# A change to a kernel

A Trainium2 kernel in raw Bass. Each change is traced through the code before it is run; then its result is given, and at the end why.

## The inputs

From the reference program:

~~~python
kernel_name = 'mk_adj_resnorm_d2_adj_r2_705a81'
~~~

The reference program's inputs, by name, type and shape:

~~~text
x: float32 [16, 512, 256]
adj: float32 [512, 512]
L0_gnn_weight: float32 [256, 256]
L0_gnn_bias: float32 [256]
L1_gnn_w_qkv: float32 [256, 768]
L1_gnn_w_proj: float32 [256, 256]
L1_gnn_b_proj: float32 [256]
L1_gnn_ln_gamma: float32 [256]
L1_gnn_ln_beta: float32 [256]
~~~

## The kernel

This version passes the check below. Parts that the changes do not touch are left out, as marked.

~~~python
import concourse.bass as bass
from concourse import mybir
from contextlib import ExitStack
def gcn_attention_resnorm_kernel(nc: bass.Bass, x, adj, w_gcn, b_gcn, w_qkv, w_proj, b_proj, ln_gamma, ln_beta, out):
    f32, f32r, bf16 = mybir.dt.float32, mybir.dt.float32r, mybir.dt.bfloat16
    ALU, ACT, AX = mybir.AluOpType, mybir.ActivationFunctionType, mybir.AxisListType
    B, N, D = x.shape
    P = 128
    T = N // P
    C = D // P
    HD = 32
    G = C
    J = P // HD
    H = G * J
    SCALE = float(HD) ** -0.5
    EPS = 1e-5
    NEG = -1e30
    KS = 3 * HD
    KC = KS + 2
    SLOTS = 16
    QUAD = J * T
    TILES = G * QUAD
    UNITS = TILES // 2
    ST_BANKS = 3
    MS_RING, PT_RING = 4, 4
    LN1_STEPS, LN2_STEPS = 12, 32
    LOADS = 3 * 16
    x_v = x.rearrange("b (t p) i -> b p t i", p=P)
    out_v = out.rearrange("b (t p) i -> b p t i", p=P)
    def minus(b, k):
        return b - k if isinstance(b, int) else (b[0], b[1] - k)
    def live(b):
        return not isinstance(b, int) or 0 <= b < B
    def parity(b):
        return (b if isinstance(b, int) else b[1]) % 2
    def index(b):
        return b if isinstance(b, int) else b[0] * 2 + b[1]
    def upto(per, b, k):
        return per * b + k if isinstance(b, int) else b[0] * (2 * per) + (per * b[1] + k)
    def clipped(per, b, k):
        return min(upto(per, b, k), per * B) if isinstance(b, int) else upto(per, b, k)
    def upto_parity(per, b, k):
        return per * (b // 2) + k if isinstance(b, int) else b[0] * per + (per * (b[1] // 2) + k)
    def wait(eng, sem, value):
        if not isinstance(value, int) or value > 0:
            eng.wait_ge(sem, value)
    with ExitStack() as ctx:
        def sb(name, shape, dt=f32):
            return ctx.enter_context(nc.sbuf_tensor(name, shape, dt))
        def sem(name):
            return ctx.enter_context(nc.semaphore(name))
        at_hi, at_lo = (sb(f"at_{p}", [P, T, N], f32r) for p in ("hi", "lo"))
        negmask = sb("negmask", [P, T, N], bf16)
        negmask_t = sb("negmask_t", [P, T, N], bf16)
        ident_b = sb("ident_b", [P, P], bf16)
        wg_hi, wg_lo = (sb(f"wg_{p}", [P, C, D], f32r) for p in ("hi", "lo"))
        wq_hi, wq_lo = (sb(f"wq_{p}", [P, C, 3 * D], f32r) for p in ("hi", "lo"))
        wp_hi, wp_lo = (sb(f"wp_{p}", [P, C, D], f32r) for p in ("hi", "lo"))
        ident = sb("ident", [P, P])
        gamma, beta = sb("gamma", [P, D]), sb("beta", [P, D])
        bias_g, bias_p = sb("bias_g", [P, D]), sb("bias_p", [P, D])
        x_raw = sb("x_raw", [P, 2, D])
        x_hi, x_lo = (sb(f"x_{p}", [P, T, D], f32r) for p in ("hi", "lo"))
        xb = sb("xb", [P, T, D])
        z_hi, z_lo = (sb(f"z_{p}", [P, C, N], f32r) for p in ("hi", "lo"))
        yt_hi, yt_lo = (sb(f"yt_{p}", [P, C, N], f32r) for p in ("hi", "lo"))
        y = sb("y", [P, 2, T, D])
        yb = sb("yb", [P, 2, T, D])
        stage_hi, stage_lo = (sb(f"stage_{p}", [P, 2, N], f32r) for p in ("hi", "lo"))
        q_stack, k_stack = ([sb(f"{n}_stack{p}", [P, H, N], f32r) for p in range(2)] for n in "qk")
        v = sb("v", [P, 2, T, D])
        neg_s = sb("neg_s", [P, MS_RING, N])
        pt = sb("pt", [P, PT_RING, 2, N])
        ot_hi, ot_lo = (sb(f"ot_{p}", [P, G, N], f32r) for p in ("hi", "lo"))
        o = sb("o", [P, T, D])
        neg_max = sb("neg_max", [P, 2, TILES])
        sums, ln_sums = sb("sums", [P, TILES]), sb("ln_sums", [P, TILES])
        c_col = sb("c_col", [P, QUAD])
        c_parts = sb("c_parts", [P, G, 2, QUAD], f32r)
        c_rows = sb("c_rows", [2 * QUAD, P], f32r)
        stats = [sb(f"stats{n}", [P, T, 6]) for n in range(3)]
        mean_var = [sb(f"mean_var{n}", [P, T, 2]) for n in range(3)]
        var_eps, root, rstd = ([sb(f"{s}{n}", [P, T]) for n in range(3)] for s in ("var_eps", "root", "rstd"))
        adj_raw = pt[:, 0:2, :, :].rearrange("p a b n -> p (a b) n")
        wq_raw = y[:, :, :, :].rearrange("p a t d -> p (a t d)")[:, 0:C * 3 * D].rearrange("p (c d) -> p c d", c=C)
        yb_flat = yb[:, :, :, :].rearrange("p a t d -> p (a t) d")
        wg_raw, wp_raw = yb_flat[:, 0:C, :], yb_flat[:, C:2 * C, :]
        d_inv = sb("d_inv", [P, T])
        deg, deg_pos, deg_root = (sums[:, n * T:(n + 1) * T] for n in range(3))
        ps = ctx.enter_context(nc.psum_tensor("ps", [P, 8, N], f32))
        ST, SA, AV, MISC = 0, 3, 5, 6
        w_loaded, x_loaded, stored = (sem(n) for n in ("w_loaded", "x_loaded", "stored"))
        x_late = sem("x_late")
        adj_loaded = [sem(f"adj_loaded{h}") for h in range(2)]
        q_loaded, k_loaded = ([[sem(f"{n}_loaded{p}{g}") for g in range(G)] for p in range(2)] for n in "qk")
        c_loaded = [sem(f"c_loaded{g}") for g in range(G)]
        ident_made, ones_made, deg_step, root_made = (sem(n) for n in ("ident_made", "ones_made", "deg_step", "root_made"))
        adj_t_made, at_hi_set, at_set, consts_made = (
            sem(n) for n in ("adj_t_made", "at_hi_set", "at_set", "consts_made"))
        w_hi_set, w_lo_set = sem("w_hi_set"), sem("w_lo_set")
        z_sum, gcn_sum, yt_made, qk_sum, v_sum, proj_sum = (
            sem(n) for n in ("z_sum", "gcn_sum", "yt_made", "qk_sum", "v_sum", "proj_sum"))
        sa_made, ct_made, st_made, av_made = (sem(n) for n in ("sa_made", "ct_made", "st_made", "av_made"))
        z_hi_set, r_set, yt_hi_set, qk_hi_set, v_set, o_set = (
            sem(n) for n in ("z_hi_set", "r_set", "yt_hi_set", "qk_hi_set", "v_set", "o_set"))
        row_exp, ln_sum_set, p_exp, ot_hi_set = (
            sem(n) for n in ("row_exp", "ln_sum_set", "p_exp", "ot_hi_set"))
        ln1_root, ln2_root = sem("ln1_root"), sem("ln2_root")
        x_hi_set, x_split, z_lo_set, yt_lo_set, qk_lo_set, ot_lo_set = (
            sem(n) for n in ("x_hi_set", "x_split", "z_lo_set", "yt_lo_set", "qk_lo_set", "ot_lo_set"))
        row_max, c_step, c_rows_set, ln1_step, y_set, ln2_step, res_set = (
            sem(n) for n in ("row_max", "c_step", "c_rows_set", "ln1_step", "y_set", "ln2_step", "res_set"))
        yb_set, xb_set, yo_set = sem("yb_set"), sem("xb_set"), sem("yo_set")
        block = ctx.enter_context(nc.Block())
        def run(eng, step):
            for i in range(-2, B + 2):
                step(i)
        def filling(i):
            return i == -1
        def x_tiles(b, h):
            return o[:, 2:4, :] if b == 0 and h == 1 else x_raw[:, :, :]
        def x_ready(b, h):
            return (x_late, 16) if b == 0 and h == 1 else (x_loaded, 16 * h + 16 if b == 0 else upto(32, b, 16 * h))
        def first_step(i):
            return isinstance(i, int) and i == -2
        def ahead(eng, value):
            return value if isinstance(value, int) else eng.to_reg(value)
        def score_tile(k):
            return k // QUAD, k % QUAD // J, k % J
        def column(k):
            g, t, j = score_tile(k)
            return g * QUAD + j * T + t
        def misc_bank(number):
            return MISC + number % 2
        def st_bank(u, n):
            turn = 2 * u + n
            return ST + turn % ST_BANKS, max(h for h in range(turn - 2 * ST_BANKS, turn)
                                             if h % (2 * UNITS) % ST_BANKS == turn % ST_BANKS)
        def unit_of_slot(i, s):
            return (i, s - 12) if s >= 12 else (minus(i, 1), s + 4)
        def by_head(w):
            return w[:, :, 0:2 * D].rearrange("p c (g j d) -> p c g d j", j=J, d=HD)
        def as_stacked(w):
            return w[:, :, 0:2 * D].rearrange("p c (g d j) -> p c g d j", j=J, d=HD)
        weights = [(wg_hi[:, :, :], wg_lo[:, :, :], wg_raw)] + [(as_stacked(wq_hi)[:, c, g], as_stacked(wq_lo)[:, c, g], by_head(wq_raw)[:, c, g])
                   for c in range(C) for g in range(2 * G)] + [
                   (wq_hi[:, :, 2 * D:], wq_lo[:, :, 2 * D:], wq_raw[:, :, 2 * D:]),
                   (wp_hi[:, :, :], wp_lo[:, :, :], wp_raw)]
        @block.sync
        def _(sp):
            for h in range(2):
                tiles = slice(2 * h, 2 * h + 2)
                sp.dma_start(adj_raw[:, tiles, :], adj.rearrange("(t p) m -> p t m", p=P)[:, tiles, :]).then_inc(adj_loaded[h], 16)
            sp.dma_start(x_raw[:, :, :], x_v[0][:, 0:2, :]).then_inc(x_loaded, 16)
            sp.dma_start(o[:, 2:4, :], x_v[0][:, 2:4, :]).then_inc(x_late, 16)
            sp.dma_start(wg_raw, w_gcn.rearrange("(c p) d -> p c d", p=P)).then_inc(w_loaded, 16)
            sp.dma_start(wp_raw, w_proj.rearrange("(c p) d -> p c d", p=P)).then_inc(w_loaded, 16)
            sp.dma_start(wq_raw, w_qkv.rearrange("(c p) d -> p c d", p=P)).then_inc(w_loaded, 16)
            for tile, row in ((bias_g, b_gcn), (bias_p, b_proj), (gamma, ln_gamma), (beta, ln_beta)):
                sp.dma_start(tile[:, :], row.partition_broadcast(P)).then_inc(w_loaded, 16)
            def load_x(b, h):
                if live(b):
                    free, biased = ahead(sp, upto(T, b, 2 * h)), ahead(sp, upto(2, b, h))
                    wait(sp, x_split, free)
                    wait(sp, xb_set, biased)
                    sp.dma_start(x_raw[:, :, :], x_v[index(b)][:, 2 * h:2 * h + 2, :]).then_inc(x_loaded, 16)
            def load_c(b, g):
                if live(b):
                    sp.wait_ge(c_rows_set, upto(G, b, g + 1))
                    for n in range(2):
                        row = q_stack[parity(b)][KS + n:KS + n + 1, g * J:(g + 1) * J, :]
                        sp.dma_start(row.rearrange("o j (t p) -> o (j t) p", p=P).bitcast(f32),
                                     c_rows[n * QUAD:(n + 1) * QUAD, :].bitcast(f32)).then_inc(c_loaded[g], 16)
            def load_stack(b, g, which):
                if live(b):
                    split = ahead(sp, upto(2 * G, b, 2 * g + which + 1))
                    free = ahead(sp, upto(2 * UNITS, minus(b, 2), (g + 1) * 2 * UNITS // G))
                    sp.wait_ge(qk_lo_set, split)
                    wait(sp, st_made, free)
                    stack = (q_stack, k_stack)[which][parity(b)]
                    done = (q_loaded, k_loaded)[which][parity(b)][g]
                    parts = ((stage_hi, stage_lo, stage_hi), (stage_hi, stage_hi, stage_lo))[which]
# ... lines 183 to 185 left out
            def store(b):
                if live(b):
                    given = ahead(sp, upto(T, b, T))
                    sp.wait_ge(res_set, given)
                    sp.dma_start(out_v[index(b)], o[:, :, :]).then_inc(stored, 16)
            def step(i):
                if i != 0:
                    load_stack(i, 1, 1)
                if not first_step(i):
                    load_x(minus(i, -2), 0)
                if i == 0:
                    load_stack(0, 1, 0)
                load_c(minus(i, 1), 1)
                if not first_step(i):
                    load_x(minus(i, -2), 1)
                if i == 0:
                    load_stack(0, 1, 1)
                load_stack(minus(i, -1), 0, 0)
                load_stack(minus(i, -1), 0, 1)
                load_c(i, 0)
                if not filling(i):
                    load_stack(minus(i, -1), 1, 0)
                store(minus(i, 2))
            run(sp, step)
            sp.wait_ge(stored, 16 * B)
        @block.tensor
        def _(pe):
            def split_sum(dst, pairs):
                terms = [(a, b) for (ah, al), (bh, bl) in pairs for a, b in ((ah, bh), (al, bh), (ah, bl))]
                for n, (a, b) in enumerate(terms):
                    last = nc.tensor.matmul(dst, a, b, start=n == 0, stop=n == len(terms) - 1)
                return last
            pe.wait_ge(ident_made, 2)
            for h in range(2):
                pe.wait_ge(adj_loaded[h], 16)
                for m in range(T):
                    for t in range(2 * h, 2 * h + 2):
                        last = nc.tensor.transpose(ps[:, m, t * P:(t + 1) * P], adj_raw[:, t, m * P:(m + 1) * P], ident[:, :])
                    if h == 1:
                        last.then_inc(adj_t_made, 1)
            pe.wait_ge(ones_made, 2)
            def aggregate(b, c, half):
                if live(b):
                    if half == 0:
                        wait(pe, qk_lo_set, upto(2 * G, minus(b, 1), c + 1))
                    pe.wait_ge(at_set, 2 * half + 2)
                    pe.wait_ge(x_split, upto(T, b, 2 * half + 2))
                    cols = slice(c * P, (c + 1) * P)
                    terms = [(p, q) for t in (2 * half, 2 * half + 1)
                             for p, q in ((x_hi[:, t, cols], at_hi[:, t, :]), (x_lo[:, t, cols], at_hi[:, t, :]),
                                          (x_hi[:, t, cols], at_lo[:, t, :]))]
                    for n, (p, q) in enumerate(terms):
                        last = nc.tensor.matmul(ps[:, misc_bank(c), :], p, q, start=half == 0 and n == 0,
                                                stop=half == 1 and n == len(terms) - 1)
                    if half == 1:
                        last.then_inc(z_sum, 1)
            def gcn(b, t):
                if live(b):
                    h, n = t // 2, t % 2
                    if n == 0:
                        pe.wait_ge(w_lo_set, len(weights))
                        pe.wait_ge(z_lo_set, upto(C, b, C))
                        if h == 1 and b != 1:
                            wait(pe, qk_lo_set, upto(2 * G, minus(b, 1), 3))
                    rows, dst = slice(t * P, (t + 1) * P), ps[:, misc_bank(1 - h), n * D:(n + 1) * D]
                    last = split_sum(dst, [((z_hi[:, c, rows], z_lo[:, c, rows]), (wg_hi[:, c, :], wg_lo[:, c, :]))
                                           for c in range(C)])
                    if n == 1:
                        last.then_inc(gcn_sum, 1)
            def transpose_y(b, c):
                if live(b):
                    if b == 1:
                        pe.wait_ge(qk_lo_set, upto(2 * G, 0, 2 * G))
                    wait(pe, v_set, upto(2, minus(b, 1), c + 1))
                    wait(pe, o_set, upto(2, minus(b, 3), c + 1))
                    pe.wait_ge(y_set, upto(T, b, T))
                    for t in range(T):
                        last = nc.tensor.transpose(ps[:, misc_bank(c), t * P:(t + 1) * P],
                                                   y[:, parity(b), t, c * P:(c + 1) * P], ident[:, :])
                    last.then_inc(yt_made, 1)
            def queries_keys(b, g, which):
                if live(b):
                    if g == 0 and which == 0:
                        pe.wait_ge(yt_lo_set, upto(C, b, C))
                    if g and b == 0:
                        pe.wait_ge(v_set, which + 1)
                    elif g:
                        pe.wait_ge(qk_lo_set, upto(2 * G, b, which + 1))
                        pe.wait_ge(z_lo_set, clipped(C, minus(b, -1), which + 1))
                        if which:
                            pe.wait_ge(r_set, clipped(2, minus(b, -1), 1))
                    cols = slice(which * D + g * P, which * D + (g + 1) * P)
                    split_sum(ps[:, misc_bank(2 * g + which), :],
                              [((wq_hi[:, c, cols], wq_lo[:, c, cols]), (yt_hi[:, c, :], yt_lo[:, c, :]))
                               for c in range(C)]).then_inc(qk_sum, 1)
            def values(b, h):
                if live(b):
                    if b:
                        pe.wait_ge(qk_lo_set, upto(2 * G, b, h + 3))
                    pe.wait_ge(r_set, clipped(2, minus(b, -1), 2))
                    for n in range(2):
                        rows = slice((2 * h + n) * P, (2 * h + n + 1) * P)
                        last = split_sum(ps[:, misc_bank(h), n * D:(n + 1) * D],
                                         [((yt_hi[:, c, rows], yt_lo[:, c, rows]),
                                           (wq_hi[:, c, 2 * D:3 * D], wq_lo[:, c, 2 * D:3 * D])) for c in range(C)])
                    last.then_inc(v_sum, 1)
            def project(b, h):
                if live(b):
                    wait(pe, o_set, upto(2, minus(b, 1), h + 1))
                    pe.wait_ge(v_set, clipped(2, minus(b, -2), h + 1))
                    if h == 0:
# ... lines 297 to 302 left out
            def wait_turn(b, turn):
                before = turn - 2
                if before == 4:
                    wait(pe, c_rows_set, upto(G, minus(b, 1), 2))
                elif before == 21:
                    wait(pe, c_rows_set, upto(G, b, 1))
                else:
                    tile = before if before < 4 else before - 1 if before < 21 else before - 2
                    value = upto(TILES, b, tile + 1)
                    wait(pe, row_max, min(value, TILES * B) if isinstance(value, int) else value)
            def score(b, k):
                if live(b):
                    g, t, j = score_tile(k)
                    if k % QUAD == 0:
                        pe.wait_ge(consts_made, 1)
                        pe.wait_ge(q_loaded[parity(b)][g], upto_parity(LOADS, b, LOADS))
                        pe.wait_ge(k_loaded[parity(b)][g], upto_parity(LOADS, b, LOADS))
                    turn = k if k < 4 else k + 1 if k < 20 else k + 2
                    wait_turn(b, turn)
                    nc.tensor.matmul(ps[:, SA + turn % 2, :], q_stack[parity(b)][0:KS, g * J + j, t * P:(t + 1) * P],
                                     k_stack[parity(b)][0:KS, g * J + j, :], start=True, stop=True).then_inc(sa_made, 1)
            def transpose_c(b, g):
                if live(b):
                    turn = (21, 4)[g]
                    pe.wait_ge(c_step, upto(3 * G, b, 3 * g + 3))
                    wait_turn(minus(b, -g), turn)
                    nc.tensor.transpose(ps[0:2 * QUAD, SA + turn % 2, 0:P],
                                        c_parts[:, g, :, :].rearrange("p h c -> p (h c)").bitcast(f32),
                                        ident[:, :]).then_inc(ct_made, 1)
            def score_t(b, u):
                if live(b):
                    g, m, p = u // (2 * T), u // 2 % T, u % 2
                    for n in range(2):
                        h = g * J + 2 * p + n
                        bank, before = st_bank(u, n)
                        wait(pe, p_exp, upto(2 * UNITS, b, before + 1))
                        nc.tensor.matmul(ps[:, bank, :], ident_b[:, :], negmask_t[:, m, :], start=True, stop=False)
                        if u % (2 * T) == 0 and n == 0:
                            pe.wait_ge(c_loaded[g], upto(32, b, 32))
                        nc.tensor.matmul(ps[:, bank, :], k_stack[parity(b)][0:KC, h, m * P:(m + 1) * P],
                                         q_stack[parity(b)][0:KC, h, :], start=False, stop=True).then_inc(st_made, 1)
            def weigh(b, g, m):
                if live(b):
                    if m == 0:
                        wait(pe, ot_lo_set, upto(G, b, g))
                        pe.wait_ge(v_set, upto(2, b, 2))
                    pe.wait_ge(p_exp, upto(2 * UNITS, b, 2 * (g * 2 * T + 2 * m + 2)))
                    for j in range(J):
                        u = 2 * m + j // 2
                        h = g * J + j
                        last = nc.tensor.matmul(ps[j * HD:(j + 1) * HD, AV, :], v[:, parity(b), m, h * HD:(h + 1) * HD],
                                                pt[:, u % PT_RING, j % 2, :], start=m == 0, stop=m == T - 1)
                    last.then_inc(av_made, 1)
            def step(i):
                first, front, back = minus(i, -2), minus(i, -1), minus(i, 2)
                for s in range(SLOTS):
                    score_t(*unit_of_slot(i, s))
                    score(i, 2 * s)
                    score(i, 2 * s + 1)
                    if s % 2 == 1:
                        n = (s - 15) % 16 // 2
                        weigh(i if s == 15 else minus(i, 1), n // T, n % T)
                    if s in (0, 1):
                        values(i, s)
                    if s in (2, 3):
                        if i == 0:
                            queries_keys(0, 1, s - 2)
                        project(back, s - 2)
                    if s == 4:
                        transpose_y(front, 0)
                        transpose_y(front, 1)
                    if s in (6, 7):
                        queries_keys(front, 0, s - 6)
                    if 8 <= s < 12:
                        c, half = ((s - 8) % 2, (s - 8) // 2) if first_step(i) else ((s - 8) // 2, (s - 8) % 2)
                        aggregate(first, c, half)
                    if s in (12, 15) and not filling(i):
                        queries_keys(front, 1, s // 15)
                    if s in (13, 14):
                        gcn(first, 2 * s - 26)
                        gcn(first, 2 * s - 25)
                    if s == 1:
                        transpose_c(minus(i, 1), 1)
                    if s == 9:
                        transpose_c(i, 0)
            run(pe, step)
        @block.scalar
        def _(act):
            def at_hi_part(m):
                act.wait_ge(adj_t_made, m + 1)
                nc.scalar.activation(at_hi[:, m, :], ps[:, m, :], ACT.Copy).then_inc(at_hi_set, 1)
            at_hi_part(0)
            at_hi_part(1)
            act.wait_ge(deg_step, 4)
            nc.scalar.activation(deg_root[:, :], deg[:, :], ACT.Sqrt).then_inc(root_made, 1)
            at_hi_part(2)
            at_hi_part(3)
            nc.scalar.preload_act_table_set("natural_log_exp_and_others")
            act.wait_ge(w_loaded, 16 * 7)
            for hi, _, raw in weights:
                nc.scalar.activation(hi, raw, ACT.Copy).then_inc(w_hi_set, 1)
            def z_hi_part(b, c):
                if live(b):
                    act.wait_ge(z_sum, upto(C, b, c + 1))
                    nc.scalar.activation(z_hi[:, c, :], ps[:, misc_bank(c), :], ACT.Copy).then_inc(z_hi_set, 1)
            def yt_hi_part(b, c):
                if live(b):
                    act.wait_ge(yt_made, upto(C, b, c + 1))
                    nc.scalar.activation(yt_hi[:, c, :], ps[:, misc_bank(c), :], ACT.Copy).then_inc(yt_hi_set, 1)
            def qk_hi(b, g, which):
                if live(b):
                    act.wait_ge(qk_sum, upto(2 * G, b, 2 * g + which + 1))
                    loaded = (q_loaded, k_loaded)[which]
                    if g:
                        act.wait_ge(loaded[parity(b)][0], upto_parity(LOADS, b, LOADS))
                    else:
                        wait(act, loaded[1 - parity(b)][G - 1], upto_parity(LOADS, minus(b, 1), LOADS))
                    nc.scalar.activation(stage_hi[:, which, :], ps[:, misc_bank(2 * g + which), :], ACT.Copy,
                                         scale=(SCALE, 1.0)[which]).then_inc(qk_hi_set, 1)
            def v_copy(b, h):
                if live(b):
                    act.wait_ge(v_sum, upto(2, b, h + 1))
                    nc.scalar.activation(v[:, parity(b), 2 * h:2 * h + 2, :], ps[:, misc_bank(h), :], ACT.Copy).then_inc(v_set, 1)
            def ot_round(b, g):
                if live(b):
                    act.wait_ge(av_made, upto(G * T, b, (g + 1) * T))
                    wait(act, proj_sum, upto(2, b, 0))
                    nc.scalar.activation(ot_hi[:, g, :], ps[:, AV, :], ACT.Copy).then_inc(ot_hi_set, 1)
            def exp_t(b, u):
                if live(b):
                    for n in range(2):
                        act.wait_ge(st_made, upto(2 * UNITS, b, 2 * u + n + 1))
                        if n == 0:
                            wait(act, av_made, upto(G * T, b, (u - PT_RING) // 2 + 1))
                        nc.scalar.activation(pt[:, u % PT_RING, n, :], ps[:, st_bank(u, n)[0], :],
                                             ACT.Exp).then_inc(p_exp, 1)
            def exp_row(b, k):
                if live(b):
                    act.wait_ge(row_max, upto(TILES, b, k + 1))
                    col = slice(column(k), column(k) + 1)
                    nc.scalar.activation(neg_s[:, k % MS_RING, :], neg_s[:, k % MS_RING, :], ACT.Exp, bias=neg_max[:, parity(b), col],
                                         scale=-1.0, accum_out=sums[:, col]).then_inc(row_exp, 1)
            def ln_sum(b, g):
                if live(b):
                    act.wait_ge(row_exp, upto(TILES, b, (g + 1) * QUAD))
                    cols = slice(g * QUAD, (g + 1) * QUAD)
                    nc.scalar.activation(ln_sums[:, cols], sums[:, cols], ACT.Ln).then_inc(ln_sum_set, 1)
            def inverse_root(b, n):
                if live(b):
                    step_sem, root_sem, steps, k, per, at = (
                        (ln1_step, ln1_root, LN1_STEPS, 9, 2, 0), (ln2_step, ln2_root, LN2_STEPS, 9, 4, 0),
                        (ln2_step, ln2_root, LN2_STEPS, 29, 4, 2))[n]
                    act.wait_ge(step_sem, upto(steps, b, k))
                    nc.scalar.activation(root[n][:, :], var_eps[n][:, :], ACT.Ln).then_inc(root_sem, 1)
                    act.wait_ge(root_sem, upto(per, b, at + 1))
                    nc.scalar.activation(root[n][:, :], root[n][:, :], ACT.Exp, scale=-0.5).then_inc(root_sem, 1)
            def step(i):
                first, front, last, back = minus(i, -2), minus(i, -1), minus(i, 1), minus(i, 2)
                for s in range(SLOTS):
                    exp_row(i if s else last, (2 * s - 2) % TILES)
                    if s == 0 and i != 0:
                        qk_hi(i, 1, 1)
                    if s in (1, 2):
                        v_copy(i, s - 1)
                    if s in (3, 4) and i == 0:
                        qk_hi(0, 1, s - 3)
                    if s == 5:
                        yt_hi_part(front, 0)
                        yt_hi_part(front, 1)
                    if s in (7, 8):
                        qk_hi(front, 0, s - 7)
                    if s == 13 and not filling(i):
                        qk_hi(front, 1, 0)
                    if s in (6, 14):
                        ot_round(last, (s - 6) // 8)
                    exp_row(i if s else last, (2 * s - 1) % TILES)
                    if s in (10, 12):
                        z_hi_part(first, (s - 10) // 2)
                    if s == 1:
                        inverse_root(front, 0)
                    if s == 7:
                        inverse_root(back, 1)
                    if s == 12:
                        inverse_root(back, 2)
                    exp_t(*unit_of_slot(i, s))
                    if s == 0:
                        ln_sum(last, 1)
                    if s == 8:
                        ln_sum(i, 0)
            run(act, step)
        @block.vector
        def _(dve):
            deg_n = [0]
            def deg_link(ins):
                deg_n[0] += 1
                ins.then_inc(deg_step, 1)
                dve.wait_ge(deg_step, deg_n[0])
            def at_lo_part(m):
                dve.wait_ge(at_hi_set, m + 1)
                nc.vector.tensor_tensor(at_lo[:, m, :], ps[:, m, :], at_hi[:, m, :].bitcast(f32),
                                        ALU.subtract).then_inc(at_set, 1)
            def make_masks():
                nc.vector.tensor_scalar(negmask[:, :, :], adj_raw, 0.0, NEG, ALU.is_equal, ALU.mult)
                dve.wait_ge(ident_made, 2)
                nc.vector.tensor_copy(ident_b[:, :], ident[:, :])
                nc.vector.tensor_scalar(negmask_t[:, :, :], ps[:, 0:4, :], 0.0, NEG, ALU.is_equal,
                                        ALU.mult).then_inc(consts_made, 1)
            for h in range(2):
                dve.wait_ge(adj_loaded[h], 16)
                tiles = slice(2 * h, 2 * h + 2)
                deg_link(nc.vector.reduce_sum(d_inv[:, tiles], adj_raw[:, tiles, :], axis=AX.X))
            deg_link(nc.vector.tensor_scalar(deg_pos[:, :], d_inv[:, :], 0.0, None, ALU.is_gt))
            deg_link(nc.vector.tensor_scalar_max(deg[:, :], d_inv[:, :], 1e-30))
            at_lo_part(0)
            dve.wait_ge(root_made, 1)
# ... lines 518 to 522 left out
            def split_x(b, t):
                if live(b):
                    if t == 0:
                        wait(dve, gcn_sum, upto(2, b, 0))
                    if t % 2 == 0:
                        dve.wait_ge(*x_ready(b, t // 2))
                    raw = x_tiles(b, t // 2)[:, t % 2, :]
                    nc.vector.tensor_scalar(x_hi[:, t, :], raw, d_inv[:, t:t + 1], None, ALU.mult).then_inc(x_hi_set, 1)
                    dve.wait_ge(x_hi_set, upto(T, b, t + 1))
                    nc.vector.scalar_tensor_tensor(x_lo[:, t, :], raw, d_inv[:, t:t + 1], x_hi[:, t, :].bitcast(f32),
                                                   ALU.mult, ALU.subtract).then_inc(x_split, 1)
            def r_add(b, h):
                if live(b):
                    dve.wait_ge(gcn_sum, upto(2, b, h + 1))
                    dve.wait_ge(xb_set, upto(2, b, h + 1))
                    wait(dve, yb_set, upto(2, minus(b, 2), h + 1))
                    for n in range(2):
                        t = 2 * h + n
                        last = nc.vector.scalar_tensor_tensor(y[:, parity(b), t, :], ps[:, misc_bank(1 - h), n * D:(n + 1) * D],
                                                              d_inv[:, t:t + 1], xb[:, t, :], ALU.mult, ALU.add)
                    last.then_inc(r_set, 1)
            def o_add(b, h):
                if live(b):
                    dve.wait_ge(proj_sum, upto(2, b, h + 1))
                    wait(dve, stored, upto(16, b, 0))
                    tiles = slice(2 * h, 2 * h + 2)
                    nc.vector.tensor_tensor(o[:, tiles, :], ps[:, misc_bank(h), :].rearrange("p (t d) -> p t d", d=D),
                                            bias_p[:, :].unsqueeze(1).to_broadcast([P, 2, D]), ALU.add).then_inc(o_set, 1)
            def remainder(lo, hi, bank):
                return nc.vector.tensor_tensor(lo, ps[:, bank, :], hi.bitcast(f32), ALU.subtract)
            def z_lo_part(b, c):
                if live(b):
                    dve.wait_ge(z_hi_set, upto(C, b, c + 1))
                    remainder(z_lo[:, c, :], z_hi[:, c, :], misc_bank(c)).then_inc(z_lo_set, 1)
            def yt_lo_part(b, c):
                if live(b):
                    dve.wait_ge(yt_hi_set, upto(C, b, c + 1))
                    remainder(yt_lo[:, c, :], yt_hi[:, c, :], misc_bank(c)).then_inc(yt_lo_set, 1)
            def qk_lo(b, g, which):
                if live(b):
                    dve.wait_ge(qk_hi_set, upto(2 * G, b, 2 * g + which + 1))
                    nc.vector.scalar_tensor_tensor(stage_lo[:, which, :], ps[:, misc_bank(2 * g + which), :], (SCALE, 1.0)[which],
                                                   stage_hi[:, which, :].bitcast(f32), ALU.mult,
                                                   ALU.subtract).then_inc(qk_lo_set, 1)
            def ot_lo_part(b, g):
                if live(b):
                    dve.wait_ge(ot_hi_set, upto(G, b, g + 1))
                    remainder(ot_lo[:, g, :], ot_hi[:, g, :], AV).then_inc(ot_lo_set, 1)
            def c_column(b, g):
                if live(b):
# ... lines 573 to 581 left out
            def c_row_copy(b, g):
                if live(b):
                    dve.wait_ge(ct_made, upto(G, b, g + 1))
                    wait(dve, c_loaded[1 - g], upto(32, b, 32 * g))
                    turn = (21, 4)[g]
                    nc.vector.tensor_copy(c_rows[:, :], ps[0:2 * QUAD, SA + turn % 2, 0:P]).then_inc(c_rows_set, 1)
            def mask_and_max(b, k):
                if live(b):
                    g, t, j = score_tile(k)
                    made, free = ahead(dve, upto(TILES, b, k + 1)), ahead(dve, upto(TILES, b, k - MS_RING + 1))
                    dve.wait_ge(consts_made, 1)
                    dve.wait_ge(sa_made, made)
                    wait(dve, row_exp, free)
                    nc.vector.tensor_tensor_reduce(
                        out=neg_s[:, k % MS_RING, :], in0=ps[:, SA + (k if k < 4 else k + 1 if k < 20 else k + 2) % 2, :],
                        in1=negmask[:, t, :], scale=-1.0, scalar=3e38, op0=ALU.add, op1=ALU.min,
                        accum_out=neg_max[:, parity(b), column(k):column(k) + 1]).then_inc(row_max, 1)
            def tile_stats(n, chain, src, tiles):
                for t in tiles:
                    nc.vector.bn_stats(stats[n][:, t, :], src[:, t, :]).then_inc(chain, 1)
            def finish_stats(n, chain, per, b, k):
                given = ahead(dve, upto(per, b, k))
                dve.wait_ge(consts_made, 1)
                dve.wait_ge(chain, given)
                for t in range(T):
                    nc.vector.bn_aggr(mean_var[n][:, t, :], stats[n][:, t, :]).then_inc(chain, 1)
                dve.wait_ge(chain, upto(per, b, k + T))
                nc.vector.tensor_scalar_add(var_eps[n][:, :], mean_var[n][:, :, 1], EPS).then_inc(chain, 1)
            def newton(n, chain, per, b, k, root_sem, root_value):
                dve.wait_ge(root_sem, root_value)
                nc.vector.tensor_tensor(rstd[n][:, :], root[n][:, :], root[n][:, :], ALU.mult).then_inc(chain, 1)
                dve.wait_ge(chain, upto(per, b, k + 1))
                nc.vector.scalar_tensor_tensor(rstd[n][:, :], rstd[n][:, :], -0.5, var_eps[n][:, :], ALU.mult,
                                               ALU.mult).then_inc(chain, 1)
                dve.wait_ge(chain, upto(per, b, k + 2))
                nc.vector.scalar_tensor_tensor(rstd[n][:, :], rstd[n][:, :], 1.5, root[n][:, :], ALU.add,
                                               ALU.mult).then_inc(chain, 1)
                dve.wait_ge(chain, upto(per, b, k + 3))
            def ln1_stats(b, h):
                if live(b):
                    dve.wait_ge(r_set, upto(2, b, h + 1))
                    tile_stats(0, ln1_step, y[:, parity(b), :, :], (2 * h, 2 * h + 1))
                    if h == 1:
                        finish_stats(0, ln1_step, LN1_STEPS, b, T)
            def ln1_finish(b):
                if live(b):
                    newton(0, ln1_step, LN1_STEPS, b, 9, ln1_root, upto(2, b, 2))
                    for t in range(T):
                        tile = y[:, parity(b), t, :]
                        nc.vector.tensor_scalar(tile, tile, mean_var[0][:, t, 0:1], rstd[0][:, t:t + 1], ALU.subtract,
                                                ALU.mult).then_inc(y_set, 1)
            def ln2_stats(b, h):
                if live(b):
                    dve.wait_ge(o_set, upto(2, b, h + 1))
                    tile_stats(1, ln2_step, o[:, :, :], (2 * h, 2 * h + 1))
                    if h == 1:
                        finish_stats(1, ln2_step, LN2_STEPS, b, T)
            def ln2_rstd(b):
                if live(b):
                    newton(1, ln2_step, LN2_STEPS, b, 9, ln2_root, upto(4, b, 2))
# ... lines 642 to 653 left out
            def ln3_stats(b):
                if live(b):
                    dve.wait_ge(ln2_step, upto(LN2_STEPS, b, 20))
                    tile_stats(2, ln2_step, o[:, :, :], range(T))
                    finish_stats(2, ln2_step, LN2_STEPS, b, 20 + T)
            def ln3_finish(b):
                if live(b):
                    newton(2, ln2_step, LN2_STEPS, b, 29, ln2_root, upto(4, b, 4))
                    for t in range(T):
                        nc.vector.tensor_scalar(o[:, t, :], o[:, t, :], mean_var[2][:, t, 0:1], rstd[2][:, t:t + 1],
                                                ALU.subtract, ALU.mult).then_inc(res_set, 1)
            def step(i):
                first, front, last, back = minus(i, -2), minus(i, -1), minus(i, 1), minus(i, 2)
                for s in range(SLOTS):
                    if s == 0 and i != 0:
                        qk_lo(i, 1, 1)
                    if s in (3, 4) and i == 0:
                        qk_lo(0, 1, s - 3)
                    if s in (3, 4):
                        o_add(back, s - 3)
                    if s == 5:
                        yt_lo_part(front, 0)
                        yt_lo_part(front, 1)
                    if s in (7, 8):
                        qk_lo(front, 0, s - 7)
                    if s == 13 and not filling(i):
                        qk_lo(front, 1, 0)
                    if s in (14, 15):
                        r_add(first, s - 14)
                    if s == 1:
                        c_column(last, 1)
                    if s == 9:
                        c_column(i, 0)
                    if s == 2:
                        c_row_copy(last, 1)
                    if s == 10:
                        c_row_copy(i, 0)
                    if s in (6, 14):
                        ot_lo_part(last, (s - 6) // 8)
                    mask_and_max(i, 2 * s)
                    mask_and_max(i, 2 * s + 1)
                    if s in (10, 12):
                        z_lo_part(first, (s - 10) // 2)
                    if s in (15, 0):
                        ln1_stats(first if s else front, s // 15 ^ 1)
                    if s == 2:
                        ln1_finish(front)
                    if s in (4, 6):
                        ln2_stats(back, s // 6)
                    if s == 7:
                        ln2_rstd(back)
                    if s in (8, 9):
                        ln2_add(back, s - 8)
                    if s == 11:
                        ln3_stats(back)
                    if s == 13:
                        ln3_finish(back)
                    if s in (1, 3, 5, 6) and not (first_step(i) and s < 5):
                        split_x(minus(i, -2), (1, 3, 5, 6).index(s))
                    if s == 6 and first_step(i):
                        make_masks()
            for t in range(2):
                split_x(0, t)
            for m in range(1, T):
                at_lo_part(m)
            run(dve, step)
        @block.gpsimd
        def _(pool):
            nc.gpsimd.memset(ident[:, :], 0.0).then_inc(ident_made, 1)
            pool.wait_ge(ident_made, 1)
            nc.gpsimd.affine_select(out=ident[:, :], in_=ident[:, :], compare_op=ALU.not_equal, fill=1.0, base=0,
                                    pattern=[[-1, P]], channel_multiplier=1).then_inc(ident_made, 1)
            pool.wait_ge(ident_made, 2)
            for n in range(2):
                wait(pool, ones_made, n)
                nc.gpsimd.memset(k_stack[n][KS:KC, :, :].bitcast(f32), 1.0).then_inc(ones_made, 1)
            pool.wait_ge(ones_made, 2)
            for n, (hi, lo, raw) in enumerate(weights):
                pool.wait_ge(w_hi_set, n + 1)
                nc.gpsimd.tensor_tensor(lo, raw, hi.bitcast(f32), ALU.subtract).then_inc(w_lo_set, 1)
            pool.wait_ge(w_loaded, 16 * 7)
            def add_bias(b, h):
                if live(b):
                    pool.wait_ge(*x_ready(b, h))
                    wait(pool, r_set, upto(2, minus(b, 1), h + 1))
                    nc.gpsimd.tensor_tensor(xb[:, 2 * h:2 * h + 2, :], x_tiles(b, h),
                                            bias_g[:, :].unsqueeze(1).to_broadcast([P, 2, D]), ALU.add).then_inc(xb_set, 1)
            def add_o(b, h):
                if live(b):
                    pool.wait_ge(o_set, upto(2, b, h + 1))
                    tiles = slice(2 * h, 2 * h + 2)
                    nc.gpsimd.tensor_tensor(yb[:, parity(b), tiles, :], yb[:, parity(b), tiles, :], o[:, tiles, :],
                                            ALU.add).then_inc(yo_set, 1)
            def add_beta(b, h):
                if live(b):
                    if h == 0:
                        pool.wait_ge(y_set, upto(T, b, T))
                    wait(pool, ln2_step, upto(LN2_STEPS, minus(b, 2), 16 + 4 * h))
                    tiles = slice(2 * h, 2 * h + 2)
                    nc.gpsimd.tensor_tensor(yb[:, parity(b), tiles, :], y[:, parity(b), tiles, :],
                                            beta[:, :].unsqueeze(1).to_broadcast([P, 2, D]), ALU.add).then_inc(yb_set, 1)
            def step(i):
                first = minus(i, -2)
                for s in range(SLOTS):
                    if s in (1, 6):
                        add_bias(first, s // 6)
                    if s in (4, 5):
                        add_o(minus(i, 2), s - 4)
                    if s in (10, 12):
                        add_beta(i, s // 2 - 5)
            run(pool, step)
_INS = ['x', 'adj', 'L0_gnn_weight', 'L0_gnn_bias', 'L1_gnn_w_qkv', 'L1_gnn_w_proj', 'L1_gnn_b_proj',
        'L1_gnn_ln_gamma', 'L1_gnn_ln_beta']
def kernel(**inputs):
# ... lines 768 to 773 left out
    for name in _INS:
        a = _np.ascontiguousarray(inputs[name])
        arrays[f"in_{name}"] = a
        args.append(nc.dram_tensor(f"in_{name}", a.shape, _mybir.dt.from_np(a.dtype), kind="ExternalInput").ap())
    shape = arrays["in_x"].shape
    args.append(nc.dram_tensor("out_0", shape, _mybir.dt.float32, kind="ExternalOutput").ap())
# ... lines 780 to 783 left out
~~~

## The check

Each version is built for the chip and then run in the instruction-level simulator with its race detector on. The run must end, and the outputs must be finite and agree with the reference within bounds. A version can fail by a data race, a semaphore race, a deadlock, NaN or inf, wrong values, a read of memory that it has not written, or a refusal by the build. The simulator fills memory that was never written with NaN and refuses most reads of bytes that still belong to an earlier tile.

## Change 1, to the kernel above

~~~diff
--- before.py
+++ after.py
@@ -25,6 +25,7 @@
     MS_RING, PT_RING = 4, 4
     LN1_STEPS, LN2_STEPS = 12, 32
     LOADS = 3 * 16
+    WARM = 5, 9
     x_v = x.rearrange("b (t p) i -> b p t i", p=P)
     out_v = out.rearrange("b (t p) i -> b p t i", p=P)
     def minus(b, k):
@@ -57,6 +58,7 @@
         wq_hi, wq_lo = (sb(f"wq_{p}", [P, C, 3 * D], f32r) for p in ("hi", "lo"))
         wp_hi, wp_lo = (sb(f"wp_{p}", [P, C, D], f32r) for p in ("hi", "lo"))
         ident = sb("ident", [P, P])
+        ones = sb("ones", [H * N // (N // 8), N // 8])
         gamma, beta = sb("gamma", [P, D]), sb("beta", [P, D])
         bias_g, bias_p = sb("bias_g", [P, D]), sb("bias_p", [P, D])
         x_raw = sb("x_raw", [P, 2, D])
@@ -82,7 +84,7 @@
         mean_var = [sb(f"mean_var{n}", [P, T, 2]) for n in range(3)]
         var_eps, root, rstd = ([sb(f"{s}{n}", [P, T]) for n in range(3)] for s in ("var_eps", "root", "rstd"))
         adj_raw = pt[:, 0:2, :, :].rearrange("p a b n -> p (a b) n")
-        wq_raw = y[:, :, :, :].rearrange("p a t d -> p (a t d)")[:, 0:C * 3 * D].rearrange("p (c d) -> p c d", c=C)
+        wq_raw = v[:, :, :, :].rearrange("p a t d -> p (a t d)")[:, 0:C * 3 * D].rearrange("p (c d) -> p c d", c=C)
         yb_flat = yb[:, :, :, :].rearrange("p a t d -> p (a t) d")
         wg_raw, wp_raw = yb_flat[:, 0:C, :], yb_flat[:, C:2 * C, :]
         d_inv = sb("d_inv", [P, T])
@@ -90,7 +92,7 @@
         ps = ctx.enter_context(nc.psum_tensor("ps", [P, 8, N], f32))
         ST, SA, AV, MISC = 0, 3, 5, 6
         w_loaded, x_loaded, stored = (sem(n) for n in ("w_loaded", "x_loaded", "stored"))
-        x_late = sem("x_late")
+        x_late, g_loaded, ones_loaded = (sem(n) for n in ("x_late", "g_loaded", "ones_loaded"))
         adj_loaded = [sem(f"adj_loaded{h}") for h in range(2)]
         q_loaded, k_loaded = ([[sem(f"{n}_loaded{p}{g}") for g in range(G)] for p in range(2)] for n in "qk")
         c_loaded = [sem(f"c_loaded{g}") for g in range(G)]
@@ -153,11 +155,16 @@
                 sp.dma_start(adj_raw[:, tiles, :], adj.rearrange("(t p) m -> p t m", p=P)[:, tiles, :]).then_inc(adj_loaded[h], 16)
             sp.dma_start(x_raw[:, :, :], x_v[0][:, 0:2, :]).then_inc(x_loaded, 16)
             sp.dma_start(o[:, 2:4, :], x_v[0][:, 2:4, :]).then_inc(x_late, 16)
-            sp.dma_start(wg_raw, w_gcn.rearrange("(c p) d -> p c d", p=P)).then_inc(w_loaded, 16)
+            sp.dma_start(wg_raw, w_gcn.rearrange("(c p) d -> p c d", p=P)).then_inc(g_loaded, 16)
+            sp.dma_start(bias_g[:, :], b_gcn.partition_broadcast(P)).then_inc(g_loaded, 16)
             sp.dma_start(wp_raw, w_proj.rearrange("(c p) d -> p c d", p=P)).then_inc(w_loaded, 16)
             sp.dma_start(wq_raw, w_qkv.rearrange("(c p) d -> p c d", p=P)).then_inc(w_loaded, 16)
-            for tile, row in ((bias_g, b_gcn), (bias_p, b_proj), (gamma, ln_gamma), (beta, ln_beta)):
+            for tile, row in ((bias_p, b_proj), (gamma, ln_gamma), (beta, ln_beta)):
                 sp.dma_start(tile[:, :], row.partition_broadcast(P)).then_inc(w_loaded, 16)
+            sp.wait_ge(ones_made, 1)
+            for n in range(4):
+                row = k_stack[n // 2][KS + n % 2:KS + n % 2 + 1, :, :].rearrange("o h n -> o (h n)")
+                sp.dma_start(row.rearrange("o (a b) -> o a b", b=N // 8).bitcast(f32), ones[:, :]).then_inc(ones_loaded, 16)
             def load_x(b, h):
                 if live(b):
                     free, biased = ahead(sp, upto(T, b, 2 * h)), ahead(sp, upto(2, b, h))
@@ -223,7 +230,10 @@
                         last = nc.tensor.transpose(ps[:, m, t * P:(t + 1) * P], adj_raw[:, t, m * P:(m + 1) * P], ident[:, :])
                     if h == 1:
                         last.then_inc(adj_t_made, 1)
-            pe.wait_ge(ones_made, 2)
+            def keep_warm(count):
+                for _ in range(count):
+                    nc.tensor.matmul(ps[:, AV, 0:2 * P], adj_raw[:, 0, 0:P], adj_raw[:, 0, 0:2 * P], start=True, stop=True)
+            keep_warm(WARM[0])
             def aggregate(b, c, half):
                 if live(b):
                     if half == 0:
@@ -243,7 +253,7 @@
                 if live(b):
                     h, n = t // 2, t % 2
                     if n == 0:
-                        pe.wait_ge(w_lo_set, len(weights))
+                        pe.wait_ge(w_lo_set, 1)
                         pe.wait_ge(z_lo_set, upto(C, b, C))
                         if h == 1 and b != 1:
                             wait(pe, qk_lo_set, upto(2 * G, minus(b, 1), 3))
@@ -266,6 +276,7 @@
             def queries_keys(b, g, which):
                 if live(b):
                     if g == 0 and which == 0:
+                        pe.wait_ge(w_lo_set, len(weights))
                         pe.wait_ge(yt_lo_set, upto(C, b, C))
                     if g and b == 0:
                         pe.wait_ge(v_set, which + 1)
@@ -338,6 +349,7 @@
                         wait(pe, p_exp, upto(2 * UNITS, b, before + 1))
                         nc.tensor.matmul(ps[:, bank, :], ident_b[:, :], negmask_t[:, m, :], start=True, stop=False)
                         if u % (2 * T) == 0 and n == 0:
+                            pe.wait_ge(ones_loaded, 4 * 16)
                             pe.wait_ge(c_loaded[g], upto(32, b, 32))
                         nc.tensor.matmul(ps[:, bank, :], k_stack[parity(b)][0:KC, h, m * P:(m + 1) * P],
                                          q_stack[parity(b)][0:KC, h, :], start=False, stop=True).then_inc(st_made, 1)
@@ -381,6 +393,8 @@
                     if s in (13, 14):
                         gcn(first, 2 * s - 26)
                         gcn(first, 2 * s - 25)
+                    if s == 14 and first_step(i):
+                        keep_warm(WARM[1])
                     if s == 1:
                         transpose_c(minus(i, 1), 1)
                     if s == 9:
@@ -398,8 +412,10 @@
             at_hi_part(2)
             at_hi_part(3)
             nc.scalar.preload_act_table_set("natural_log_exp_and_others")
-            act.wait_ge(w_loaded, 16 * 7)
-            for hi, _, raw in weights:
+            act.wait_ge(g_loaded, 32)
+            for n, (hi, _, raw) in enumerate(weights):
+                if n == 1:
+                    act.wait_ge(w_loaded, 16 * 5)
                 nc.scalar.activation(hi, raw, ACT.Copy).then_inc(w_hi_set, 1)
             def z_hi_part(b, c):
                 if live(b):
@@ -505,6 +521,7 @@
                 nc.vector.tensor_scalar(negmask[:, :, :], adj_raw, 0.0, NEG, ALU.is_equal, ALU.mult)
                 dve.wait_ge(ident_made, 2)
                 nc.vector.tensor_copy(ident_b[:, :], ident[:, :])
+            def make_mask_t():
                 nc.vector.tensor_scalar(negmask_t[:, :, :], ps[:, 0:4, :], 0.0, NEG, ALU.is_equal,
                                         ALU.mult).then_inc(consts_made, 1)
             for h in range(2):
@@ -601,7 +618,6 @@
                     nc.vector.bn_stats(stats[n][:, t, :], src[:, t, :]).then_inc(chain, 1)
             def finish_stats(n, chain, per, b, k):
                 given = ahead(dve, upto(per, b, k))
-                dve.wait_ge(consts_made, 1)
                 dve.wait_ge(chain, given)
                 for t in range(T):
                     nc.vector.bn_aggr(mean_var[n][:, t, :], stats[n][:, t, :]).then_inc(chain, 1)
@@ -710,8 +726,10 @@
                         ln3_finish(back)
                     if s in (1, 3, 5, 6) and not (first_step(i) and s < 5):
                         split_x(minus(i, -2), (1, 3, 5, 6).index(s))
-                    if s == 6 and first_step(i):
+                    if s == 12 and first_step(i):
                         make_masks()
+                    if s == 5 and filling(i):
+                        make_mask_t()
             for t in range(2):
                 split_x(0, t)
             for m in range(1, T):
@@ -724,20 +742,24 @@
             nc.gpsimd.affine_select(out=ident[:, :], in_=ident[:, :], compare_op=ALU.not_equal, fill=1.0, base=0,
                                     pattern=[[-1, P]], channel_multiplier=1).then_inc(ident_made, 1)
             pool.wait_ge(ident_made, 2)
-            for n in range(2):
-                wait(pool, ones_made, n)
-                nc.gpsimd.memset(k_stack[n][KS:KC, :, :].bitcast(f32), 1.0).then_inc(ones_made, 1)
-            pool.wait_ge(ones_made, 2)
-            for n, (hi, lo, raw) in enumerate(weights):
+            def split_weight(n):
+                hi, lo, raw = weights[n]
                 pool.wait_ge(w_hi_set, n + 1)
                 nc.gpsimd.tensor_tensor(lo, raw, hi.bitcast(f32), ALU.subtract).then_inc(w_lo_set, 1)
-            pool.wait_ge(w_loaded, 16 * 7)
             def add_bias(b, h):
                 if live(b):
                     pool.wait_ge(*x_ready(b, h))
                     wait(pool, r_set, upto(2, minus(b, 1), h + 1))
                     nc.gpsimd.tensor_tensor(xb[:, 2 * h:2 * h + 2, :], x_tiles(b, h),
                                             bias_g[:, :].unsqueeze(1).to_broadcast([P, 2, D]), ALU.add).then_inc(xb_set, 1)
+            nc.gpsimd.memset(ones[:, :], 1.0).then_inc(ones_made, 1)
+            split_weight(0)
+            pool.wait_ge(g_loaded, 32)
+            for h in range(2):
+                add_bias(0, h)
+            for n in range(1, len(weights)):
+                split_weight(n)
+            pool.wait_ge(w_loaded, 16 * 5)
             def add_o(b, h):
                 if live(b):
                     pool.wait_ge(o_set, upto(2, b, h + 1))
@@ -755,7 +777,7 @@
             def step(i):
                 first = minus(i, -2)
                 for s in range(SLOTS):
-                    if s in (1, 6):
+                    if s in (1, 6) and not first_step(i):
                         add_bias(first, s // 6)
                     if s in (4, 5):
                         add_o(minus(i, 2), s - 4)
~~~

### Trace

1. The hunks, in order.
- `WARM = 5, 9` is added.
- SBUF `ones` is added, [H*N//(N//8), N//8].
- `wq_raw` moves from `y` to `v`.
- Semaphores `g_loaded` and `ones_loaded` are added.
- SP: `wg_raw` and `bias_g` now increment `g_loaded`; four DMAs copy `ones` into rows KS and KS+1 of both `k_stack`s.
- PE: the wait `ones_made, 2` goes; `keep_warm(5)` writes bank AV; `gcn` waits `w_lo_set` 1; `queries_keys` takes the full count; `score_t` waits `ones_loaded` 64; `keep_warm(9)` runs at i=-2, s=14.
- ACT: weight 0 waits `g_loaded` 32, and weights from 1 on wait `w_loaded` 80.
- DVE: `make_masks` is split, at i=-2 s=12 and i=-1 s=5; `finish_stats` loses `wait_ge(consts_made, 1)`.
- Pool: the stack memsets go; `ones` is filled; `add_bias(0, h)` moves ahead of weights 1 and up and is skipped at i=-2.

2. Sizes. SLOTS = 16 with `mask_and_max(i, 2*s+1)` covers 32 tiles, so T=4, G=C=2, J=4, H=8, QUAD=16, N=512, D=256. `ones` is 4096//64 = 64 partitions by 64 fp32, 256 bytes per partition. The SBUF total before the change: adjacency and masks 24576, `ident_b` 256, weights 20480, `ident` 512, four rows 4096, `x_raw` 2048, x splits 8192, `xb` 4096, z, yt, y and yb 32768, stages 8192, four stacks 65536, `v` 8192, `neg_s` 8192, `pt` 16384, ot 8192, `o` 4096, small tiles about 1900; about 217.7 kB in all. The Trainium skill gives 224 KiB active (229376 bytes), and about 208 KiB after descriptor scratch. The passing version is already above the second figure (212992), so the bound for this build is not that one. With 256 more bytes, 11 kB remain under the first.

3. Is `wq_raw` safe in `v`? It needs 2*768 = 1536 elements out of 2*4*256 = 2048. The first other writer of `v` is `v_copy(0, 0)` at i=0, s=1, after `v_sum`. PE issues `values(0, 0)` after `queries_keys(0, 0, 0)` (i=-1, s=6), which holds `pe.wait_ge(w_lo_set, len(weights))`. That count is 1+8+1+1 = 11, reached only when Pool has read every raw weight, and Pool waits for ACT through `w_hi_set`. The chain orders every raw read before the write.

4. Does freeing `y` permit the weaker `gcn` wait? `r_add(0, h)` writes `y` parity 0 after `gcn_sum`. Formerly the full `w_lo_set` count guarded `wq_raw` there; now nothing of the weights lives in `y`. `gcn` reads only `wg_hi` and `wg_lo`, which is weights[0], so count 1 covers both. `wg_raw` and `wp_raw` stay in `yb` parity 0, first rewritten by `add_beta(0, 0)` at Pool i=0, s=10, and `add_beta(0, 1)` at s=12; Pool's own reads are covered by its `r_set` wait in `add_bias(2, 0)` at i=0, s=1, which follows PE's full `w_lo_set` count, and ACT's reads are covered by `w_hi_set`.

5. Load counts. `g_loaded`: wg and bias_g, 2*16 = 32, waited in full. `w_loaded`: wp, wq, bias_p, gamma, beta, 5*16 = 80, waited in full. Both are full totals, so no partial increment can satisfy a wait early. `bias_p` and `gamma` on DVE carry no printed wait of their own; `o_add` follows `proj_sum`, which follows PE's wait for 11 splits, which follows ACT's wait for 80. `beta` on Pool is behind `w_loaded` 80.

6. The ones rows. Pool fills `ones` right after the identity and increments `ones_made` to 1; SP waits 1. Pool waits on no DMA before that, so SP cannot stall there; all earlier loads are already issued. The destination is [1, 64, 64] from row KS + n%2 of stack n//2 (n=0: stack 0 row 96; n=3: stack 1 row 97); the source is [64, 64]. Both have 4096 elements, and `load_c` copies in the same form, [1,16,128] from [16,128]. Partition is dim 0 of the destination, so no later dim steps partitions. Four increments give 64; `score_t` waits `4 * 16` before the first matmul that reads `0:KC`, and later ones follow on PE. `score` reads only rows `0:KS`. The stack's left-out lines in `load_stack` cannot be checked; its declared parts are three, of HD rows each by `KS = 3 * HD`.

7. Does removing PE's `ones_made` wait drop any other ordering? It followed the adjacency transposes and preceded `aggregate`, which has `at_set` and `x_split` waits of its own. Nothing else hung on it in the printed lines.

8. `keep_warm`. Operands are fp32 [128,128] and [128,256] in SBUF, output 256 fp32 columns of bank 5, legal for PE. `adj_raw` was waited for by `adj_loaded` on PE. Could `exp_t` overwrite `pt` during the second batch? `exp_t(0, 0)` comes at i=0, s=12 after `st_made` 1, issued by PE after the nine matmuls; the skill states that matmuls start and complete in program order. Bank 5 is next written by `weigh` with `start=m == 0`, and ACT or DVE read it only after `av_made`. No reader overlaps.

9. Masks. `make_masks` at i=-2, s=12 reads `adj_raw` and `ident`, both waited for. `make_mask_t` at i=-1, s=5 reads banks 0 to 3. PE's next writer there is `score(0, 0)`, turn 0, bank 3, behind `consts_made` 1; `score_t(0, 0)` comes at s=12 on the same queue. ACT's reads of those banks ended with `at_hi_set`, waited for by `at_lo_part`. At i=-1 PE uses MISC banks 6 and 7 only. `ident_b` and `negmask` precede the increment on DVE, whose queue is FIFO and which drains each op; many ops with waits now lie between them.

10. Deadlock through `consts_made`? `ln1_stats(0, 1)` runs at i=-1, s=0, before `make_mask_t` at s=5 on one queue. Had `finish_stats` kept its wait, DVE would block there for ever. The diff deletes exactly that line. Remaining printed waits, in `score` and `mask_and_max`, are first live at i=0. What that wait ordered for `finish_stats`: `stats`, `mean_var` and `var_eps`, which no mask touches, and `chain` still covers them.

11. Pool's moved `add_bias`. For b=0 it waits `x_loaded` 16, `x_late` 16 and `g_loaded` 32; its `r_set` value is negative, hence skipped. `xb_set` reaches 2 once, because i=-2 is now skipped. `load_x(1, 0)` still waits `xb_set` 2 and `x_split` 4, so `x_raw` survives its readers. Pool reaches split 0 after ACT's first weight, whose own wait is only on DMAs and which stands behind ACT's waits for `adj_t_made` and `deg_step`; ACT's later wait needs only DMAs. `gcn(0)` then needs one split and z, so `r_add` can proceed: no cycle.

12. Weighing. No step found a fault. The riskiest new access is the raw qkv weight sharing `v` with `v_copy`, closed by `pe.wait_ge(w_lo_set, len(weights))` in `queries_keys`; next is the late mask, closed by removal of the `finish_stats` wait and by `score`'s `consts_made`. Residual doubt lies in the left-out lines. The forecast is a pass.

Verdict before the run: it passes the check (chance of passing: 88 in 100).

### Result

The version passed the check.

## Why change 1 passed

A near version failed with a data race:

~~~text
RaceCondition: Serialization hazard (Pool instruction with Q7 core 6 writing SBUF partitions 96-111 then Pool instruction with Q7 core 0 writing SBUF partitions 96-111): the earlier instruction is Pool instruction #20 and engine Pool is only synchronized with Pool instructions through #7 when the current instruction issues; two Q7 cores both reading, or both writing, the same 16 SBUF partitions at the same time can corrupt data and hang the Pool engine (seen on trn2 hardware). Make the Pool engine wait for the earlier instruction's completion before it issues the current one.
Earlier instruction:
[cut]
~~~

From that version to this one (the hunks that bear on the fault; 3 others are left out):

~~~diff
--- before.py
+++ after.py
@@ -59,4 +59,5 @@
         wp_hi, wp_lo = (sb(f"wp_{p}", [P, C, D], f32r) for p in ("hi", "lo"))
         ident = sb("ident", [P, P])
+        ones = sb("ones", [H * N // (N // 8), N // 8])
         gamma, beta = sb("gamma", [P, D]), sb("beta", [P, D])
         bias_g, bias_p = sb("bias_g", [P, D]), sb("bias_p", [P, D])
@@ -161,4 +162,8 @@
             for tile, row in ((bias_p, b_proj), (gamma, ln_gamma), (beta, ln_beta)):
                 sp.dma_start(tile[:, :], row.partition_broadcast(P)).then_inc(w_loaded, 16)
+            sp.wait_ge(ones_made, 1)
+            for n in range(4):
+                row = k_stack[n // 2][KS + n % 2:KS + n % 2 + 1, :, :].rearrange("o h n -> o (h n)")
+                sp.dma_start(row.rearrange("o (a b) -> o a b", b=N // 8).bitcast(f32), ones[:, :]).then_inc(ones_loaded, 16)
             def load_x(b, h):
                 if live(b):
@@ -345,5 +350,5 @@
                         nc.tensor.matmul(ps[:, bank, :], ident_b[:, :], negmask_t[:, m, :], start=True, stop=False)
                         if u % (2 * T) == 0 and n == 0:
-                            pe.wait_ge(ones_made, 2)
+                            pe.wait_ge(ones_loaded, 4 * 16)
                             pe.wait_ge(c_loaded[g], upto(32, b, 32))
                         nc.tensor.matmul(ps[:, bank, :], k_stack[parity(b)][0:KC, h, m * P:(m + 1) * P],
@@ -749,4 +753,5 @@
                     nc.gpsimd.tensor_tensor(xb[:, 2 * h:2 * h + 2, :], x_tiles(b, h),
                                             bias_g[:, :].unsqueeze(1).to_broadcast([P, 2, D]), ALU.add).then_inc(xb_set, 1)
+            nc.gpsimd.memset(ones[:, :], 1.0).then_inc(ones_made, 1)
             split_weight(0)
             pool.wait_ge(g_loaded, 32)
@@ -756,8 +761,4 @@
                 split_weight(n)
             pool.wait_ge(w_loaded, 16 * 5)
-            for n in range(2):
-                wait(pool, ones_made, n)
-                nc.gpsimd.memset(k_stack[n][KS:KC, :, :].bitcast(f32), 1.0).then_inc(ones_made, 1)
-            pool.wait_ge(ones_made, 2)
             def add_o(b, h):
                 if live(b):
~~~

The likeliest place to break was the placement of the ones rows, partitions 96 and 97 of each `k_stack`. The message gives the rule: two Q7 cores writing the same 16 partitions must be separated by a wait for the earlier Pool instruction's completion.

The near version ran `nc.gpsimd.memset(k_stack[n][KS:KC, :, :].bitcast(f32), 1.0)` after the weight splits. That output starts at partition 96, so core 0 writes there; an operation on 128 partitions from 0 uses core 6. In between stood only `pool.wait_ge(w_loaded, 16 * 5)`, which waits for DMAs. Pool #20 is likely the last `split_weight`; the pair is not named.

This version fills `ones[:, :]`, 64 partitions from 0, so a given core meets the same partitions as in its neighbours, and SP copies the rows by DMA after `sp.wait_ge(ones_made, 1)`. All printed Pool compute operands now start at partition 0. `pe.wait_ge(ones_loaded, 4 * 16)` orders the copies before the first matmul over `0:KC`.

In the kernel before the change the same memsets stood between `pool.wait_ge(ident_made, 2)` and `pool.wait_ge(ones_made, 2)`.

On a chip. No chip run of this version is shown, and a pass in the simulator leaves that open.

The trace in hindsight. The forecast was right. Step 6 decided most: it followed the fill of `ones`, the four DMAs and the wait for 64. The trace never compared the start partitions of consecutive Pool instructions, so the hazard that this edit removes was neither raised nor closed.

Step 11 is false where it says "its `r_set` value is negative, hence skipped": `upto(2, -1, h + 1)` is -1 for h = 0 but 0 for h = 1; both are skipped because `wait` needs a value above 0.

The result settles the doubt over SBUF space for this build. Step 6 noted the left-out part of `load_stack`; the run in the simulator showed no conflict from it.

To carry over. When a Pool memset on a partition slice moves among Pool operations on all partitions, compare start partitions: cores are counted from each operand's start, and differing starts need a wait on the earlier instruction's completion.
